# A change to a kernel

A Trainium2 kernel in raw Bass for eight cores. Each change is traced through the code before it is run; then its result is given, and at the end why.

## The inputs

The reference program's inputs, by name, type and shape, before any split over the cores:

~~~text
L0_attn_h_t: float32 [4, 1024, 128]
L0_attn_W_DQ: float32 [128, 32]
L0_attn_b_DQ: float32 [32]
L0_attn_W_UQ: float32 [32, 1024]
L0_attn_b_UQ: float32 [1024]
L0_attn_W_DKV: float32 [128, 32]
L0_attn_b_DKV: float32 [32]
L0_attn_W_UK: float32 [32, 1024]
L0_attn_b_UK: float32 [1024]
L0_attn_W_UV: float32 [32, 1024]
L0_attn_b_UV: float32 [1024]
L0_attn_W_QR: float32 [32, 256]
L0_attn_b_QR: float32 [256]
L0_attn_W_KR: float32 [128, 32]
L0_attn_b_KR: float32 [32]
L0_attn_W_O: float32 [1024, 128]
L0_attn_b_O: float32 [128]
L0_ffn_wqkv: float32 [2, 128, 1536]
L0_ffn_q_scale: float32 [2, 64]
L0_ffn_k_scale: float32 [2, 64]
L0_ffn_wo: float32 [2, 512, 128]
L0_ffn_ln_g: float32 [2, 128]
L0_ffn_ln_b: float32 [2, 128]
L0_ffn_w1: float32 [2, 128, 682]
L0_ffn_b1: float32 [2, 682]
L0_ffn_w2: float32 [2, 341, 128]
L0_ffn_b2: float32 [2, 128]
L0_c: float32 [4, 128]
L0_wmod: float32 [128, 768]
~~~

## The kernel

This version passes the check below. Parts that the changes do not touch are left out, as marked.

~~~python
from contextlib import ExitStack
import numpy as np
import concourse.bass as bass
from concourse import mybir
ALU = mybir.AluOpType
ACT = mybir.ActivationFunctionType
AX = mybir.AxisListType
F32 = mybir.dt.float32
F16 = mybir.dt.float16
BF16 = mybir.dt.bfloat16
P = 128
B, S, D = 4, 1024, 128
NCORES = 8
T, NT = 116, 5
NQ = T * NT
# ... lines 16 to 21 left out
H, DK, DC, DR = 8, 128, 32, 32
LAT = DC + DR
QK_SCALE = float(DK + DR) ** -0.5
# ... lines 25 to 30 left out
QQ = NQ // 4
STACK = P // DC
NQB = 3
SPLIT = 3 * DC
DEPTH, LH, LD, WIN = 2, 8, 64, 64
HALO = DEPTH * (WIN + 2)
assert OWN + TR * NR == S and NQ == OWN + LEAD and 2 * OWN + LEAD >= S + HALO and TOKENS == OWN + WIN
INNER = LH * LD
PAIRS = LH // 2
LOC_SCALE = 8.0
HID = D * 4 * 2 // 3
FC = 3
FCW = [P, P, HID - 2 * P]
# ... lines 44 to 50 stand in the diff
    at, n = {}, 0
    for name, width in widths.items():
        at[name] = (n, width)
        n += width
    return at, n
EARLY, EARLY_W = columns(ident=P, ct=1, wcols=2 * D, wdown=P + SPLIT, bkv=1, bq=1, bv=DC, flag=1)
MLA_QK, MLA_QK_W = columns(uq=(DC + 1) * H, uk=DC * H)
MLA_VO, MLA_VO_W = columns(uv=(DC + 1) * H, o=D * H)
FFN, FFN_W = columns(wqkv=3 * INNER, qs=LD, ks=LD, wo=PAIRS * D, w1=2 * FPAD, b1=2 * FC, lng=1, lnb=1, w2=FC * D)
def wait(eng, sem, n):
    if n > 0:
        eng.wait_ge(sem, n)
class Bank:
    def __init__(self, ctx, nc, g, name, width=BANK):
        self.data = ctx.enter_context(nc.psum_tensor(name, [P, width], F32))
        self.full, self.free = g.sem(f"{name}_full"), g.sem(f"{name}_free")
# ... lines 67 to 70 left out
    def wait_free(self, pe, key):
        wait(pe, self.free, self.turns[key][1])
    def wait_full(self, eng, key, part=0):
        eng.wait_ge(self.full, self.turns[key][0] + part)
    def wait_read(self, eng, key, but=0):
        eng.wait_ge(self.free, self.turns[key][2] - but)
# ... lines 77 to 79 left out
def latent_keys(nc, g):
    with ExitStack() as ctx:
        sb, sem = g.sba, g.sem
# ... lines 83 to 102 left out
        x_in = [sem("x_own_in"), sem("x_rest_in")]
        early_in, mla_in, rows_in = sem("early_in"), sem("mla_qk_in"), sem("rows_in")
        exp_c, den = sb("exp_c", [P, 1]), sb("den", [P, 2])
        exp_done, silu_step, mod_mm, mod_ev = sem("exp_c_done"), sem("silu_step"), sem("mod_mm"), sem("mod_ev")
        stat_done, var_ln, rstd_raw, rstd_step, xn_done = (sem(n) for n in ("stat_done", "var_ln", "rstd_raw", "rstd_step", "xn_done"))
        xT_mm, hT_done, k_mm, cq_mm = (sem(n) for n in ("xT_mm", "hT_done", "k_mm", "cq_mm"))
        cq_hi, wq_mm, wq_hi, eps_set = (sem(n) for n in ("cq_hi", "wq_mm", "wq_hi", "eps_set"))
        g.k_mm = k_mm
        ones_set, thrice = sem("ones_set"), sem("thrice")
# ... lines 112 to 129 left out
        def _(pool):
            fills = [(g.k2[LAT:P, :], 0.0), (g.k2[LAT:LAT + 1, :], 1.0), (g.q2[LAT:P, :, :], 0.0)]
            fills += [(part, 0.0) for part in (g.hT[LD:P, :, 0:1], g.gT[LD:P, :, 0:1], g.kT[:, :, :, 0:WIN], g.v_mix[0:WIN, 0, :])]
# ... lines 133 to 138 left out
            pool.tensor_scalar(g.edge[:, :], ident, ec("flag")[:, 0:1], None, ALU.mult).then_inc(g.filled, 1)
        @block.vector
        def _(dve):
# ... lines 142 to 153 left out
            def deviations(k):
# ... lines 155 to 159 left out
                dve.scalar_tensor_tensor(out=half, in0=raw, scalar=-0.5, in1=raw, op0=ALU.mult, op1=ALU.mult).then_inc(rstd_step, 1)
                dve.wait_ge(rstd_step, 3 * k + 1)
                dve.tensor_tensor(prod, half, var, ALU.mult).then_inc(rstd_step, 1)
                dve.wait_ge(rstd_step, 3 * k + 2)
                dve.scalar_tensor_tensor(out=rstd[:, cols], in0=prod, scalar=1.5, in1=raw, op0=ALU.add, op1=ALU.mult).then_inc(rstd_step, 1)
            def modulation():
# ... lines 166 to 170 left out
                dve.tensor_tensor(g.silu_c[:, :], ec("ct"), den[:, 1:2], ALU.mult).then_inc(silu_step, 1)
            def normalise(k):
                dve.wait_ge(rstd_step, 3 * k + 3)
                for i in GROUPS[k]:
                    dve.tensor_scalar(xn[rows(i), i, :], x(i), mv[rows(i), i, 0:1], rstd[rows(i), i:i + 1],
                                      ALU.subtract, ALU.mult).then_inc(xn_done, 1)
            def query_weights():
                for n, full in enumerate((bank_wq[2 * DC:SPLIT, 0:H * DC].rearrange("p (h c) -> p h c", h=H), wqr[2 * DC:SPLIT])):
                    dve.wait_ge(wq_hi, n + 1)
                    for c in (n * DC, LAT + n * DC):
                        low = g.wq[2 * DC:SPLIT, :, c:c + DC]
                        dve.scalar_tensor_tensor(out=low, in0=full, scalar=QK_SCALE, in1=low, op0=ALU.mult, op1=ALU.subtract).then_inc(g.wq_lo, 1)
# ... lines 183 to 188 left out
            def modulation_operand():
                dve.wait_ge(silu_step, 3)
                dve.tensor_scalar(g.silu_cb[:, :], g.ones[:, :], g.silu_c[:, 0:1], None, ALU.mult).then_inc(g.cb_done, 1)
# ... lines 192 to 202 left out
        def _(act):
            act.preload_act_table_set(EXP_LN)
            def modulation():
                act.wait_ge(early_in, 16)
                act.activation(exp_c[:, :], ec("ct"), ACT.Exp, scale=-1.0).then_inc(exp_done, 1)
            def deviations(k):
# ... lines 209 to 211 left out
                act.activation(lnv[:, cols], mv[:, cols, 1], ACT.Ln, bias=g.eps[:, 0:1]).then_inc(var_ln, 1)
                act.wait_ge(var_ln, k + 1)
                act.activation(newton[:, 1, cols], lnv[:, cols], ACT.Exp, scale=-0.5).then_inc(rstd_raw, 1)
            def modulation_columns():
                act.wait_ge(mod_mm, 1)
                act.activation(mod_cols[:, :], bank_wq[:, BANK - 2:BANK], ACT.Identity)
                act.activation(scale1[:, :], bank_wq[:, BANK - 1:BANK], ACT.Identity, bias=1.0).then_inc(mod_ev, 1)
            def modulate(n, cols, bank, turned):
                act.wait_ge(xT_mm, turned)
                act.wait_ge(mod_ev, 1)
                act.activation(hT[:, cols], bank[:, 0:cols.stop - cols.start], ACT.Identity, bias=mod_cols[:, 0:1],
                               scale=scale1[:, 0:1]).then_inc(hT_done, 1)
            def repeat_weights():
                act.wait_ge(mla_in, 16)
                act.activation(wuq3[:, :, :].rearrange("p h (n c) -> p h n c", c=DC), wuq[:, :, None, 0:DC].to_broadcast([P, H, SPLIT // DC, DC]),
                               ACT.Identity).then_inc(thrice, 1)
            def absorbed():
                act.wait_ge(wq_mm, 1)
                act.wait_ge(rows_in, 32)
                for n, full in enumerate((bank_wq[0:SPLIT, 0:H * DC].rearrange("p (h c) -> p h c", h=H), wqr)):
                    act.activation(both(n), full[:, :, None, :].to_broadcast([SPLIT, H, 2, DC]), ACT.Identity, scale=QK_SCALE).then_inc(wq_hi, 1)
                for c in (0, LAT):
                    act.activation(g.bq[c:c + DC, :], bank_wq[0:DC, H * DC:H * DC + H], ACT.Identity, scale=QK_SCALE)
                    bias = act.activation(g.bq[c + DC:c + LAT, :], bqr[c + DC:c + LAT, :], ACT.Identity, scale=QK_SCALE)
                bias.then_inc(g.bq_set, 1)
            def queries():
                for j in range(2):
                    act.wait_ge(cq_mm, j + 1)
                    act.activation(g.cq[:, QDOWN[j]], bank_cq[j][0:SPLIT, 0:QDOWN[j].stop - QDOWN[j].start], ACT.Identity,
                                   bias=ec("bq")[0:SPLIT, :]).then_inc(cq_hi, 1)
# ... lines 242 to 295 left out
HEAD_AT = dict(
# ... lines 297 to 308 left out
    divide=((30.53,), (33.92,), (45.11,), (52.53,), (69.64,), (83.77,), (100.97,), (108.09,)))
# ... lines 310 to 312 left out
OTHER_AT = dict(
# ... lines 314 to 329 left out
    bias=-18.20)
# ... lines 331 to 333 left out
def head_order():
    out = []
    put = lambda at, name, *which: out.append((at, len(out), name, which))
    for name, heads in HEAD_AT.items():
        for u, times in enumerate(heads):
            for i, at in enumerate(times):
                if name in ("query", "rows", "place", "invert", "divide"):
# ... lines 341 to 350 left out
def latent_heads(nc, g):
    with ExitStack() as ctx:
        sb, sem = g.sba, g.sem
# ... lines 354 to 359 left out
        bank_s, bank_o = (s0, s1), (o0, o1)
# ... lines 361 to 365 left out
        neg_max = sb("neg_max", [P, 2, NT], F16)
# ... lines 367 to 369 left out
        sums, inverse, o_stack = sb("sums", [P, 2, 2, NQ]), sb("inverse", [P, QQ]), sb("o_stack", [P, H // STACK, NQ])
        mc = lambda n, w: g.mla[:, MLA_VO[n][0]:MLA_VO[n][0] + MLA_VO[n][1]].rearrange("p (h w) -> p h w", w=w)
        wuv, wout = mc("uv", DC + 1), mc("o", D)
        bank_wov, bank_mod, bank_bias = bank_s[0][:, 0:H // STACK * D], bank_s[1], bank_s[0][:, BANK // 2:BANK // 2 + D]
        bank_last = (None, *bank_s)
        gain = sb("gain", [P, DEPTH, 2, LD])
        stats = sb("stats2", [P, LT, 6])
        lnv, raw, var, half, prod = (sb(n, [P, LT]) for n in ("lnv2", "raw2", "var2", "half2", "prod2"))
        centred = sem("centred")
        stat_done, var_ln, rstd_raw, rstd_step, val_mm, val_ev = (sem(n) for n in ("stat2", "var_ln2", "rstd_raw2", "rstd_step2", "val_mm", "val_ev"))
        q_hi, bias_done = sem("q_hi"), sem("bias_done")
        s_mm, exp_done, pv_mm, sum_mm, sum_step = (sem(n) for n in ("s_mm", "exp_done", "pv_mm", "sum_mm", "sum_step"))
        ident_set = sem("ident_set")
        inverted, divided, last_mm, last_add = (sem(n) for n in ("inverted", "divided", "last_mm", "last_add"))
        bias_gated, x_biased, wov_gated, gain_done = (sem(n) for n in ("bias_gated", "x_biased", "wov_gated", "gain_done"))
        mod_mm, wov_mm, bias_mm, mod_ev, wov_ev, gate_step, gated = (
            sem(n) for n in ("mod_rows_mm", "wov_mm", "bias_mm", "mod_rows_ev", "wov_ev", "gate_step", "gated"))
# ... lines 387 to 391 left out
        adds, added = 0, {}
        for u in range(H):
            for part in SUMS[u]:
                for t in part:
                    if len(part) > 1:
                        added[u * KT + t] = adds + max(t - part.start, 1)
# ... lines 398 to 411 left out
        def _(pe):
# ... lines 413 to 433 left out
            def max_rows(u):
# ... lines 435 to 441 left out
                for t in range(NT):
                    row = LAT + 32 * (t // 4)
                    mm = pe.matmul(pair.data[row:row + 1, (t % 4) * T:(t % 4 + 1) * T], neg_max[0:T, u % 2, t:t + 1], ident_h[0:T, 0:T],
                                   start=True, stop=True)
                mm.then_inc(pair.full, 1)
            def scores(u, c):
# ... lines 448 to 457 left out
                wait(pe, exp_done, n - NSB + 1)
                half, tile = CHUNKS[c]
                cols = QSPLIT[1 if tile is None else 0]
                for i, t in enumerate(range(half * REST, (half + 1) * REST) if tile is None else (tile,)):
                    out = bank_s[n % NSB][:, i * T:(i + 1) * T] if tile is None else bank_s[n % NSB][:, 0:4 * T]
# ... lines 463 to 465 left out
            def values(u, t):
                if t == 0:
                    wait(pe, divided, u + 1 - NOB)
# ... lines 469 to 474 left out
            def sum_weights(u, n):
                part = SUMS[u][n]
                if len(part) > 1:
                    pe.wait_ge(sum_step, added[u * KT + part[-1]])
                else:
                    pe.wait_ge(exp_done, u * NCH + chunk_of[part[0]] + 1)
                of = sums[:, u % 2, n, :] if len(part) > 1 else probs[:, part[0], :]
# ... lines 482 to 484 left out
                if n == len(SUMS[u]) - 1:
                    mm.then_inc(sum_mm, 1)
                    if u == H - 1:
                        keep_warm(pe, g, bank_s[0], 9)
# ... lines 489 to 520 left out
            def absorb_bias():
# ... lines 522 to 524 left out
                for h in range(H):
                    mm = pe.matmul(bank_bias, wuv[:, h, DC:DC + 1].to_broadcast([P, P]), wout[:, h, :], start=(h == 0), stop=(h == H - 1))
                mm.then_inc(bias_mm, 1)
            run(dict(score=scores, weigh=values, max=max_scores, query=queries, rows=max_rows, sum=sum_weights, output=output,
                     values=latent_values, rows0=lambda: modulation_rows((0, 1)), rows1=lambda: modulation_rows((2, 3)),
                     absorb0=lambda: absorb_values(range(0, H // 2)), absorb1=lambda: absorb_values(range(H // 2, H)),
                     bias=absorb_bias))
        @block.scalar
        def _(act):
            def high_keys(j):
                act.wait_ge(g.k_mm, j + 1)
                act.activation(g.k1[:, j * BANK:(j + 1) * BANK], g.bank_k[j][:, :], ACT.Identity, bias=bkv).then_inc(g.k_hi, 1)
            def upper_keys():
                act.wait_ge(g.k_mm, 2)
                act.activation(g.k3[LAT:P, :], g.bank_k[1][LAT:P, :], ACT.Identity, bias=bkv[LAT:P, :]).then_inc(g.k3_done, 1)
            def key_copies(j):
                act.wait_ge(g.k_mm, j + 1)
                act.activation(g.k2[0:LAT, j * BANK:(j + 1) * BANK], g.bank_k[j][0:LAT, :], ACT.Identity, bias=bkv[0:LAT, :]).then_inc(g.k2_done, 1)
            def query_hi(u, j):
# ... lines 544 to 547 left out
                act.activation(q1[:, u % NQB, QSPLIT[j]], pair.data[:, j * BANK:j * BANK + width(j)], ACT.Identity, bias=g.bq[:, u:u + 1]).then_inc(q_hi, 1)
            def exps(u, c):
# ... lines 550 to 553 left out
                if u >= 1:
                    before = (u - 1) * KT + tiles[-1]
                    act.wait_ge(pv_mm, max(WEIGH_TURN[u - 1, t] for t in tiles))
                    wait(act, sum_step, max(added.get(before - i, 0) for i in range(len(tiles) + 1)))
                    if any(len(part) == 1 and part[0] in tiles for part in SUMS[u - 1]):
                        act.wait_ge(sum_mm, u)
                if tile is None:
                    out, of = probs[:, tiles[0]:tiles[-1] + 1, QSPLIT[1]], bank_s[n % NSB][:, 0:4 * T].rearrange("p (t n) -> p t n", n=T)
                else:
                    out, of = probs[:, tile, QSPLIT[0]], bank_s[n % NSB][:, 0:4 * T]
# ... lines 564 to 580 left out
            def deviations(i):
                tiles = slice(PARTS[LAST][i].start, PARTS[LAST][i].stop)
                act.wait_ge(stat_done, 2 * tiles.stop)
                act.activation(lnv[:, tiles], g.mv2[:, tiles, 1], ACT.Ln, bias=g.eps[:, 0:1]).then_inc(var_ln, 1)
                act.wait_ge(var_ln, i + 1)
                act.activation(raw[:, tiles], lnv[:, tiles], ACT.Exp, scale=-0.5).then_inc(rstd_raw, 1)
# ... lines 587 to 589 left out
        def _(dve):
# ... lines 591 to 604 left out
            def maximum(u, t):
                pair = pair_of["max", u, t]
                pair.wait_full(dve, ("max", u, t))
                dve.tensor_reduce(neg_max[0:T, u % 2, t:t + 1], pair.data[0:T, :], AX.X, ALU.max, negate=True).then_inc(pair.free, 1)
            def invert(u):
                dve.wait_ge(sum_mm, u + 1)
                wait(dve, divided, u)
                dve.reciprocal(inverse[:, :], bank_o[u % NOB][:, sum_part]).then_inc(inverted, 1)
            def divide(u):
                dve.wait_ge(inverted, u + 1)
                head = slice(u % STACK * DC, (u % STACK + 1) * DC)
                for j in range(4):
                    rows = slice(DC * j, DC * (j + 1))
                    div = dve.tensor_tensor(o_stack[head, u // STACK, j * QQ:(j + 1) * QQ], bank_o[u % NOB][rows, o_part], inverse[rows, :], ALU.mult)
# ... lines 619 to 632 left out
            def rows_of(i):
# ... lines 634 to 647 left out
                for t in part:
                    dve.scalar_tensor_tensor(out=g.r[:, t, :], in0=g.x[:, t, :], scalar=g.mv2[:, t, 0:1], in1=g.mod[:, 2, :],
                                             op0=ALU.subtract, op1=ALU.mult).then_inc(centred, 1)
                dve.wait_ge(rstd_raw, i + 1)
                dve.scalar_tensor_tensor(out=half[:, tiles], in0=raw[:, tiles], scalar=-0.5, in1=raw[:, tiles], op0=ALU.mult, op1=ALU.mult).then_inc(rstd_step, 1)
                dve.wait_ge(rstd_step, 3 * i + 1)
                dve.tensor_tensor(prod[:, tiles], half[:, tiles], var[:, tiles], ALU.mult).then_inc(rstd_step, 1)
                dve.wait_ge(rstd_step, 3 * i + 2)
                dve.scalar_tensor_tensor(out=g.rstd2[:, tiles], in0=prod[:, tiles], scalar=1.5, in1=raw[:, tiles], op0=ALU.add, op1=ALU.mult).then_inc(rstd_step, 1)
                dve.wait_ge(rstd_step, 3 * i + 3)
                for t in part:
                    dve.wait_ge(centred, t + 1)
                    dve.scalar_tensor_tensor(out=g.r[:, t, :], in0=g.r[:, t, :], scalar=g.rstd2[:, t:t + 1], in1=g.mod[:, 1, :],
                                             op0=ALU.mult, op1=ALU.add).then_inc(g.rows_ready, 1)
            def latent_values():
                dve.wait_ge(val_mm, 1)
                dve.tensor_tensor(g.val[:, :, 0:DC], bank_o[0][:, 0:KT * DC].rearrange("p (t c) -> p t c", c=DC),
                                  bv[:, None, :].to_broadcast([P, KT, DC]), ALU.add).then_inc(val_ev, 1)
            def bias():
# ... lines 667 to 669 left out
            run(dict(low0=lambda: low_keys(0), low1=lambda: low_keys(1), query_lo=query_lo, reduce=maximum, bias_add=bias, values_out=latent_values,
                     invert=invert, divide=divide, add=lambda stack, i: add_output(stack, i) if stack < LAST else None))
# ... lines 672 to 674 left out
        def _(pool):
            def gate(n):
# ... lines 677 to 679 left out
                pool.tensor_scalar(sgn[:, :], row, 0.0, 2.0, ALU.is_ge, ALU.mult).then_inc(gate_step, 1)
# ... lines 681 to 683 left out
                pool.tensor_tensor(mag[:, :], sgn[:, :], row, ALU.mult).then_inc(gate_step, 1)
# ... lines 685 to 687 left out
                pool.tensor_tensor(row, sgn[:, :], mag[:, :], ALU.mult).then_inc(gate_step, 1)
# ... lines 689 to 694 left out
            def gate_output():
# ... lines 696 to 698 left out
                pool.tensor_tensor(g.wov[:, :, :], g.wov[:, :, :], g.mod[:, 0:1, :].to_broadcast([P, H // STACK, D]), ALU.mult).then_inc(wov_gated, 1)
                pool.tensor_tensor(bias_g[:, :], out_bias[:, :], g.mod[:, 0, :], ALU.mult).then_inc(bias_gated, 1)
                pool.wait_ge(bias_gated, 1)
                pool.tensor_tensor(g.x[:, :, :], g.x[:, :, :], bias_g[:, None, :].to_broadcast([P, LT, D]), ALU.add).then_inc(x_biased, 1)
            def gains():
                pool.wait_ge(g.ffn_in, 16 * (DEPTH + 3))
                for l in range(DEPTH):
                    for i, n in enumerate(("qs", "ks")):
                        pool.tensor_scalar(gain[:, l, i, :], g.ffn_col(l, n), (LOC_SCALE, 1.0)[i], None, ALU.mult).then_inc(gain_done, 1)
                pool.wait_ge(gain_done, 2 * DEPTH)
            def rotary_cos(l, i):
                pool.tensor_tensor(g.rope_l[:, l, :, i, :], g.rope[:, :, i, :], gain[:, l, i:i + 1, :].to_broadcast([P, LT, LD]), ALU.mult)
            def rotary_sin(l, i):
                half = LD // 2
                for j in range(2):
                    to, of = slice(j * half, (j + 1) * half), slice((1 - j) * half, (2 - j) * half)
                    pool.tensor_tensor(g.rope_l[:, l, :, 2 + i, to], g.rope[:, :, 2 + i, to],
                                       gain[:, l, i:i + 1, of].to_broadcast([P, LT, half]), ALU.mult).then_inc(g.prepared, 1)
            def gate_down():
                w2 = g.ffn_col(DEPTH - 1, "w2").rearrange("p (c d) -> p c d", d=D)
                pool.tensor_tensor(w2, w2, g.mod[:, 3:4, :].to_broadcast([P, FC, D]), ALU.mult).then_inc(g.prepared, 1)
# ... lines 720 to 728 left out
            for u in range(H):
                if u >= 2:
                    pool.wait_ge(sum_mm, u - 1)
                for n, part in enumerate(SUMS[u]):
                    for t in part[1:]:
                        pool.wait_ge(exp_done, u * NCH + chunk_of[t] + 1)
                        wait(pool, sum_step, steps)
                        before = probs[:, t - 1, :] if t == part[1] else sums[:, u % 2, n, :]
                        pool.tensor_tensor(sums[:, u % 2, n, :], before, probs[:, t, :], ALU.add).then_inc(sum_step, 1)
# ... lines 738 to 740 left out
TILE_AT = dict(
    q=(0.83, 7.47, 12.79, 20.34, 26.50, 51.53, 73.32, 78.55, 93.09, 100.09),
    k=(-0.11, 9.43, 12.65, 24.55, 31.84, 55.65, 75.98, 82.56, 93.95, 103.54),
    v=(6.65, 10.56, 14.37, 26.23, 38.50, 58.54, 77.85, 86.12, 97.77, 102.48),
    q_out=(1.70, 6.64, 15.99, 24.71, 29.43, 54.00, 73.79, 80.20, 97.60, 101.07),
    k_out=(3.57, 8.23, 14.58, 25.40, 32.62, 54.05, 74.57, 83.40, 98.89, 109.53),
    v_out=(4.92, 11.83, 19.66, 27.85, 40.99, 64.71, 78.52, 89.32, 99.24, 110.14),
    rot_q=(2.46, 8.77, 15.68, 23.45, 32.99, 53.97, 75.96, 82.43, 97.18, 101.29),
    rot_k=(4.18, 10.70, 17.75, 24.93, 37.31, 55.78, 77.56, 84.83, 98.70, 109.76),
    sin_q=(-13.04, 15.96, 26.02, 35.77, 41.60, 55.13, 75.32, 84.14, 96.98, 103.81),
    sin_k=(4.53, 10.54, 12.36, 32.77, 46.42, 57.67, 78.20, 85.41, 97.85, 107.96),
    add_q=(7.01, 18.15, 27.70, 38.17, 44.78, 57.36, 79.67, 84.88, 98.23, 107.16),
    add_k=(9.62, 16.84, 25.69, 36.54, 48.57, 58.58, 79.86, 91.29, 101.34, 110.37),
# ... lines 754 to 760 stand in the diff
    qT_out=(11.03, 27.09, 30.74, 40.88, 52.38, 66.33, 85.86, 91.10, 111.92, 114.40),
    kT_out=(13.95, 20.11, 30.79, 45.17, 53.43, 65.87, 84.33, 93.48, 108.15, 115.84),
    score=(13.66, 26.22, 32.63, 46.43, 57.21, 65.24, 88.13, 95.72, 111.90, 116.56),
    weigh=(26.65, 35.97, 44.43, 59.05, 70.52, 80.31, 102.75, 108.74, 121.99, 125.78),
    o_out=(32.64, 37.63, 48.21, 62.06, 71.03, 81.39, 108.23, 113.31, 124.21, 130.89),
    proj=(34.44, 40.77, 48.29, 64.87, 71.54, 82.32, 111.10, 112.08, 125.56, 127.53),
    x_out=(34.76, 44.25, 49.47, 69.25, 72.92, 84.60, 113.08, 113.38, 124.54, 129.41),
# ... lines 768 to 773 stand in the diff
    turn=((21.03, 25.72), (30.80, 34.01), (40.34, 42.26), (54.41, 57.42), (60.17, 65.74), (72.43, 76.06), (96.02, 100.07), (103.04, 103.58), (118.76, 119.83), (122.48, 125.13)),
    turn_out=((22.97, 24.02), (33.54, 34.72), (41.58, 45.12), (54.01, 59.33), (62.72, 67.40), (72.97, 78.59), (97.55, 99.83), (103.98, 106.68), (119.32, 121.47), (123.32, 124.47)))
GROUP_AT = dict(
    turn_x=(38.07, 50.71, 75.04, 93.17, 112.40, 128.53),
    turn_x_out=(36.85, 52.64, 74.18, 94.42, 115.69, 133.40),
    turn_x_shift=(36.13, 51.44, 73.87, 94.93, 113.58, 130.76),
    mean=(39.36, 52.32, 76.93, 95.51, 116.33, 128.92),
    cen=(38.98, 55.68, 76.78, 95.33, 116.20, 131.66),
    cen2=(38.39, 55.03, 75.73, 98.78, 119.65, 134.01),
    var=(39.87, 57.60, 77.61, 96.75, 118.89, 132.07),
    rstd=(40.40, 55.80, 78.21, 99.18, 120.83, 135.60),
    hn=(43.32, 60.63, 80.08, 99.85, 122.04, 132.18),
    down=(49.73, 71.31, 90.63, 111.04, 133.25, 140.91),
# ... lines 787 to 798 left out
SHIFT_AT = dict(
    shift=(7.60, 9.90),
    shift_add=(7.90, 11.80))
HIDDEN_GROUPS = [[(0,), (1, 2), (3, 4)], [(0,), (1, 2), (3, 4)]]
class Tile:
    def __init__(self, n):
        self.n, self.l, self.t, self.two = n, n // LT, n % LT, n % 2
# ... lines 806 to 846 left out
        for i, at in enumerate(times):
            put(at, name, i + 1)
    return [(name, which) for _, _, name, which in sorted(out)]
def local_layers(nc, g):
    with ExitStack() as ctx:
        sb = lambda n, s, d=F32: ctx.enter_context(nc.sbuf_tensor(f"local_{n}", s, d))
        sem = lambda n: g.sem(f"local_{n}")
        ident = g.early[:, 0:P]
        sc1, a0, bank_f, sc0, bank_t, bank_p, a1, bank_o = (Bank(ctx, nc, g, f"bank_{n}") for n in ("sc1", "a0", "f", "sc0", "t", "p", "a1", "ol"))
        bank_a, bank_s = (a0, a1), (sc0, sc1)
        hT, gT, kT, v_now, v_mix, mean_w, hid, edge = g.hT, g.gT, g.kT, g.v_now, g.v_mix, g.mean_w, g.hid, g.edge
        qk, sq = sb("qk", [P, 2, 2, LH, LD]), sb("sq", [P, 2, 2, LH, LD])
        ssq, lnq, rinv_raw = sb("ssq", [P, 2, 2, LH]), sb("lnq", [P, 2 * LH]), sb("rinv_raw", [P, 2, 2, LH])
# ... lines 860 to 866 stand in the diff
        cen, cen2, lnv, rstd, hn = (sb(n, [P, W]) for n in ("cen", "cen2", "lnv", "rstd", "hn"))
        gated = sb("gated", [P, D])
# ... lines 869 to 878 stand in the diff
        col = g.ffn_col
        wqkv, w1, b1 = (lambda l: col(l, "wqkv")), (lambda l: col(l, "w1")), (lambda l: col(l, "b1"))
        wo = lambda l: col(l, "wo").rearrange("p (c d) -> p c d", d=D)
        w2 = lambda l: col(l, "w2").rearrange("p (c d) -> p c d", d=D)
        flat = lambda a: a.rearrange("p h d -> p (h d)")
        grid = lambda a: a.rearrange("p (c n) -> p c n", c=PAIRS)
        stages_in_order = local_order()
        a_of, a_uses = {}, 0
        f_of = {}
        for grp in GROUPS:
            last = grp is GROUPS[-1]
            for name in ("turn_x", "mean", "var"):
                f_of[name, grp.m] = bank_t if last else bank_f
            for n in range(len(grp.shares)):
                f_of["up", grp.m, n] = (bank_t, bank_s[0])[n % 2] if last else bank_f
            f_of["down", grp.m] = bank_s[1] if last else bank_f
        for name, which in stages_in_order:
# ... lines 896 to 899 left out
            elif name in ("qT", "kT"):
                bank_t.use((name, which[0].n), 1)
            elif name == "score":
                for h in range(2):
                    bank_s[h].use(which[0].n, 1)
# ... lines 905 to 927 left out
        def _(pe):
# ... lines 929 to 941 left out
                    f_of["down", LOAD_AFTER[i]].wait_read(pe, ("down", LOAD_AFTER[i]))
                bank_f.wait_free(pe, ("load", i))
                turn_rows(bank_f, tiles)
            def project(t, name, columns):
                bank = a_of[name, t.n]
                bank_f.wait_read(pe, ("load", LOAD_OF[t.n]))
                bank.wait_free(pe, (name, t.n))
                pe.matmul(bank.data[:, :], hT[:, t.l, t.own], wqkv(t.l)[:, columns * INNER:(columns + 1) * INNER],
                          start=True, stop=True).then_inc(bank.full, 1)
            def shift(l):
                pe.wait_ge(g.ffn_in, 16 * (DEPTH + 3))
                bank_f.wait_free(pe, ("shift", l))
                for c in range(2 * FC):
# ... lines 955 to 961 stand in the diff
                mm.then_inc(bank_t.full, 1)
            def score(t):
                bank_t.wait_read(pe, ("qT", t.n))
                bank_t.wait_read(pe, ("kT", t.n))
                for h in range(2):
                    bank_s[h].wait_free(pe, t.n)
                    pe.matmul(grid(bank_s[h].data[:, :]), g.ident_bf[:, :], g.mask[:, min(t.t, 1):min(t.t, 1) + 1, :].to_broadcast([P, PAIRS, P]),
                              start=True, stop=False)
                for p in range(PAIRS):
                    for w in range(2):
                        for h in range(2):
                            dims = slice(h * LD, (h + 1) * LD)
                            mm = pe.matmul(bank_s[h].data[w * WIN:(w + 1) * WIN, p * P:(p + 1) * P], qT[dims, t.two, p, w * WIN:(w + 1) * WIN],
                                           kT[dims, t.l, p, t.keys[w]], start=False, stop=(p == PAIRS - 1))
                            if p == PAIRS - 1 and w == 1:
                                mm.then_inc(bank_s[h].full, 1)
            def turn(t, h):
                pe.wait_ge(p_norm[h], t.n + 1)
                bank_p.wait_free(pe, (t.n, h))
                for p in range(PAIRS):
                    mm = pe.transpose(bank_p.data[:, p * P:(p + 1) * P], probs[:, t.two, h, p, :], ident)
                mm.then_inc(bank_p.full, 1)
            def weigh(t):
# ... lines 985 to 987 left out
                pe.wait_ge(v_shift[t.two], 32 * (t.n // 2 + 1))
                bank_o.wait_free(pe, t.n)
                for p in range(PAIRS):
                    for w, value in enumerate((v_mix, v_now)):
                        for h in range(2):
                            head = slice((2 * p + h) * LD, (2 * p + h + 1) * LD)
                            mm = pe.matmul(bank_o.data[h * LD:(h + 1) * LD, p * P + w * WIN:p * P + (w + 1) * WIN], value[:, t.n % NV, head],
                                           pT[:, t.two, h, p, w * WIN:(w + 1) * WIN], start=True, stop=True)
                mm.then_inc(bank_o.full, 1)
            def proj(t):
# ... lines 998 to 1000 left out
                for c in range(PAIRS):
                    mm = pe.matmul(bank.data[:, 0:D], oT[:, t.two, c, :], wo(t.l)[:, c, :], start=(c == 0), stop=(c == PAIRS - 1))
# ... lines 1003 to 1018 left out
            def up(grp, i):
# ... lines 1020 to 1022 left out
                for n, (side, c) in enumerate(grp.shares[i]):
                    at = (c + FC * side) * P
                    mm = pe.matmul(bank.data[:, n * grp.w:(n + 1) * grp.w], w1(grp.l)[:, at:at + P], hn[:, 0:grp.w], start=True, stop=True)
# ... lines 1026 to 1052 left out
            run(dict(load=warm_after(load, 2), q=lambda t: project(t, "q", 0), k=lambda t: project(t, "k", 1), v=warm_after(lambda t: project(t, "v", 2), 2),
                     qT=warm_after(lambda t: turn_heads(t, "qT", 0), 4), kT=warm_after(lambda t: turn_heads(t, "kT", 1), 3), shift=warm_shift, score=warm_score, turn=turn,
                     weigh=weigh, proj=proj, turn_x=warm_after(turn_x, 3), mean=warm_after(mean, 3), var=warm_after(var, 5), up=up, down=down))
        @block.scalar
        def _(act):
            def load_out(i):
# ... lines 1059 to 1061 left out
                act.activation(hT[0:LD, l, tiles[0] * P:tiles[0] * P + n], bank_f.data[0:LD, 0:n], ACT.Identity).then_inc(bank_f.free, 1)
            def copy_out(t, name, i):
                bank = a_of[name, t.n]
                bank.wait_full(act, (name, t.n))
                wait(act, sin_done[i], (t.n - 1) * 2)
                wait(act, ssq_raw[i], t.n - 1)
                act.activation(flat(qk[:, t.two, i]), bank.data[:, :], ACT.Identity).then_inc(copied[i], 1)
                act.activation(flat(sq[:, t.two, i]), bank.data[:, :], ACT.Square).then_inc(bank.free, 1)
# ... lines 1070 to 1073 left out
                act.activation(v_now[:, t.n % NV, :], bank.data[:, :], ACT.Identity).then_inc(bank.free, 1)
            def rnorm(t):
                act.wait_ge(ssq_done, t.n + 1)
                wait(act, rinv_raw_done, t.n)
                act.activation(lnq[:, :], ssq[:, t.two].rearrange("p i h -> p (i h)"), ACT.Ln, scale=float(2 ** LN_SHIFT)).then_inc(ln_done, 1)
                act.wait_ge(ln_done, t.n + 1)
                wait(act, newton_step, (t.n - 1) * 3)
                act.activation(rinv_raw[:, t.two].rearrange("p i h -> p (i h)"), lnq[:, :], ACT.Exp, scale=-0.5, bias=g.ln_shift[:, 0:1]).then_inc(rinv_raw_done, 1)
            def qT_out(t):
                bank_t.wait_full(act, ("qT", t.n))
                if t.n >= 2:
                    for h in range(2):
                        bank_s[h].wait_full(act, t.n - 2)
# ... lines 1087 to 1099 stand in the diff
                if t.n >= 2:
                    a_of["proj", t.n - 2].wait_full(act, ("proj", t.n - 2))
                act.activation(flat(oT[:, t.two]), bank_o.data[:, :], ACT.Identity).then_inc(bank_o.free, 1)
            def turn_x_out(grp):
                bank = f_of["turn_x", grp.m]
                bank.wait_full(act, ("turn_x", grp.m))
                act.activation(gT[0:LD, grp.l, grp.own], bank.data[0:LD, 0:grp.w], ACT.Identity).then_inc(bank.free, 1)
            def cen2_(grp):
                bank = f_of["mean", grp.m]
                bank.wait_read(act, ("mean", grp.m))
                act.activation(cen2[:, 0:grp.w], cen[:, 0:grp.w], ACT.Square).then_inc(sq_done, 1)
            def rstd_(grp):
                bank = f_of["var", grp.m]
                bank.wait_full(act, ("var", grp.m))
                act.activation(lnv[:, 0:grp.w], bank.data[:, 0:grp.w], ACT.Ln, bias=g.eps[:, 0:1]).then_inc(bank.free, 1)
                bank.wait_read(act, ("var", grp.m))
                act.activation(rstd[:, 0:grp.w], lnv[:, 0:grp.w], ACT.Exp, scale=-0.5).then_inc(rstd_done, 1)
            def gelu(grp, i):
# ... lines 1118 to 1122 left out
                for n, c in gates:
                    bank.wait_full(act, ("up", grp.m, i))
                    act.activation(gel[:, c, 0:grp.w], bank.data[:, n * grp.w:(n + 1) * grp.w], ACT.Gelu,
                                   bias=b1(grp.l)[:, FC + c:FC + c + 1]).then_inc(bank.free, 1)
# ... lines 1127 to 1131 left out
        def _(dve):
            def load_shift(i):
# ... lines 1134 to 1136 left out
                dve.tensor_copy(hT[LD:P, l, at:at + n], bank_f.data[LD:P, 0:n]).then_inc(bank_f.free, 1)
            def rotate(t, name, i):
# ... lines 1139 to 1142 left out
                dve.tensor_tensor(rot[:, t.two, i], bank.data[:, :].rearrange("p (h d) -> p h d", d=LD),
                                  g.rope_l[:, t.l, t.t:t.t + 1, i, :].to_broadcast([P, LH, LD]), ALU.mult).then_inc(bank.free, 1)
                wait(dve, ln_done, t.n - 1)
                dve.tensor_reduce(ssq[:, t.two, i, :], sq[:, t.two, i], AX.X, ALU.add).then_inc(ssq_raw[i], 1)
            def sum_k(t):
                for i in range(2):
                    dve.wait_ge(ssq_raw[i], t.n + 1)
                dve.tensor_scalar(ssq[:, t.two], ssq[:, t.two], NORM_FLOOR2, None, ALU.max).then_inc(ssq_done, 1)
            def newton_(t):
                both = lambda a: a.rearrange("p i h -> p (i h)")
                raw, half, prod = both(rinv_raw[:, t.two]), newton[:, 0, :], newton[:, 1, :]
                dve.wait_ge(rinv_raw_done, t.n + 1)
                dve.scalar_tensor_tensor(out=half, in0=raw, scalar=-0.5, in1=raw, op0=ALU.mult, op1=ALU.mult).then_inc(newton_step, 1)
# ... lines 1156 to 1168 stand in the diff
            def maximum(t, h):
                bank = bank_s[h]
                bank.wait_full(dve, t.n)
# ... lines 1172 to 1177 stand in the diff
                dve.reciprocal(rsum[:, t.two, h, :], sums[:, t.two, h, :]).then_inc(rsum_done[h], 1)
            def turn_out(t, h):
                bank_p.wait_full(dve, (t.n, h))
                weighed(dve, t.n - 2)
                dve.tensor_copy(flat(pT[:, t.two, h]), bank_p.data[:, :]).then_inc(bank_p.free, 1)
            def x_out(t):
                bank = a_of["proj", t.n]
                bank.wait_full(dve, ("proj", t.n))
                dve.tensor_tensor(g.r[:, t.t, :], g.r[:, t.t, :], bank.data[:, 0:D], ALU.add).then_inc(bank.free, 1)
            def turn_x_shift(grp):
                bank = f_of["turn_x", grp.m]
                bank.wait_full(dve, ("turn_x", grp.m))
                dve.tensor_copy(gT[LD:P, grp.l, grp.own.start + 1:grp.own.stop + 1], bank.data[LD:P, 0:grp.w]).then_inc(bank.free, 1)
            def shift_add(l):
                bank_f.wait_full(dve, ("shift", l))
                dve.tensor_tensor(b1(l), bank_f.data[:, 0:2 * FC], b1(l), ALU.add).then_inc(bank_f.free, 1)
            def cen_(grp):
                bank = f_of["mean", grp.m]
                bank.wait_full(dve, ("mean", grp.m))
                dve.tensor_tensor(cen[:, 0:grp.w], gT[:, grp.l, grp.own], bank.data[:, 0:grp.w], ALU.subtract).then_inc(bank.free, 1)
            def hn_(grp):
# ... lines 1199 to 1202 left out
                dve.scalar_tensor_tensor(out=hn[:, 0:grp.w], in0=cen[:, 0:grp.w], scalar=col(grp.l, "lng"), in1=rstd[:, 0:grp.w],
                                         op0=ALU.mult, op1=ALU.mult).then_inc(hn_done, 1)
            def hidden(grp, i):
                bank = f_of["up", grp.m, i]
                values = [(n, c) for n, (side, c) in enumerate(grp.shares[i]) if side == 0]
                if values:
# ... lines 1209 to 1215 left out
                        bank.wait_read(dve, ("up", grp.m, i), but=len(values))
                    for n, c in values:
                        w = FCW[c]
                        dve.scalar_tensor_tensor(out=hid[0:w, c, 0:grp.w], in0=bank.data[0:w, n * grp.w:(n + 1) * grp.w], scalar=b1(grp.l)[0:w, c:c + 1],
                                                 in1=gel[0:w, c, 0:grp.w], op0=ALU.add, op1=ALU.mult).then_inc(bank.free, 1)
            def r_out(grp):
                bank = f_of["down", grp.m]
                tiles = slice(grp.tiles[0], grp.tiles[-1] + 1)
                y = bank.data[:, 0:len(grp.tiles) * D].rearrange("p (t d) -> p t d", d=D)
                bank.wait_full(dve, ("down", grp.m))
                rows = g.r if grp.l + 1 < DEPTH else g.x
                if grp.l + 1 == DEPTH:
# ... lines 1228 to 1234 stand in the diff
            half = LD // 2
            def sin(t, i):
                pool.wait_ge(copied[i], t.n + 1)
                wait(pool, added_done[i], t.n - 1)
                for j in range(2):
                    to, of = slice(j * half, (j + 1) * half), slice((1 - j) * half, (2 - j) * half)
                    pool.tensor_tensor(rot_sin[:, t.two, i, :, to], qk[:, t.two, i, :, of],
                                       g.rope_l[:, t.l, t.t:t.t + 1, 2 + i, to].to_broadcast([P, LH, half]), ALU.mult).then_inc(sin_done[i], 1)
            def add(t, name, i):
# ... lines 1244 to 1253 stand in the diff
            def gate_x(t):
                if t.l + 1 == DEPTH:
                    a_of["proj", t.n].wait_read(pool, ("proj", t.n))
                    wait(pool, z_done, t.t)
                    pool.tensor_tensor(gated[:, :], g.r[:, t.t, :], g.mod[:, 3, :], ALU.mult).then_inc(z_scaled, 1)
# ... lines 1259 to 1265 stand in the diff
                here, after = t.n % NV, (t.n + 1) % NV
                a_of["v", t.n].wait_read(sp, ("v", t.n))
                weighed(sp, t.n + 1 - NV)
                sp.dma_start(v_mix[WIN:P, here, :], v_now[0:WIN, here, :]).then_inc(v_shift[t.two], 16)
                sp.dma_start(v_mix[0:WIN, after, :], v_now[WIN:P, here, :]).then_inc(v_shift[t.two], 16)
            def send(grp):
                f_of["down", grp.m].wait_read(sp, ("down", grp.m))
                for t in grp.tiles:
                    rows, to = (slice(P - WIN, P), 0) if t == 0 else (slice(0, P), t * P - WIN)
                    sp.dma_start(g.d["out"][to:to + rows.stop - rows.start], g.x[rows, t, :]).then_inc(out_sent, 16)
            for n in range(DEPTH * LT):
                shift_values(Tile(n))
# ... lines 1278 to 1283 left out
def adaln_block(nc, d):
    g = Shared()
    g.d = d
    with ExitStack() as ctx:
        sb = lambda n, s, dt=F32: ctx.enter_context(nc.sbuf_tensor(n, s, dt))
# ... lines 1289 to 1291 left out
        g.rope, g.rope_l = sb("rope", [P, LT, 4, LD]), sb("rope_l", [P, DEPTH, LT, 4, LD])
# ... lines 1293 to 1298 left out
        g.kT = sb("kT", [P, DEPTH, PAIRS, WIN + TOKENS])
        g.v_now, g.v_mix = sb("v_now", [P, NV, INNER]), sb("v_mix", [P, NV, INNER])
        g.edge, g.mean_w, g.hid = sb("edge", [P, P]), sb("mean_w", [P, P]), sb("hid", [P, FC, GROUP_W])
        g.sem = lambda n: ctx.enter_context(nc.semaphore(n))
        g.mla_in, g.ffn_in, g.filled, g.prepared, g.rows_ready = (g.sem(n) for n in ("mla_vo_in", "ffn_in", "filled", "prepared", "rows_ready"))
        g.wq_lo, g.cq_lo, g.k_lo, g.k2_done, g.k3_done = (g.sem(n) for n in ("wq_lo", "cq_lo", "k_lo", "k2_done", "k3_done"))
        g.k_hi, g.bq_set, g.cb_done = (g.sem(n) for n in ("k_hi", "bq_set", "cb_done"))
        g.block = ctx.enter_context(nc.Block())
        with ExitStack() as attention:
            sba = g.sba = lambda n, s, dt=F32: attention.enter_context(nc.sbuf_tensor(n, s, dt))
# ... lines 1309 to 1317 left out
def constants(start):
    half = np.arange(0, LD, 2, dtype=np.float32)
    inv_freq = (1.0 / np.float32(10000.0) ** (half / LD)).astype(np.float32)
    t = np.arange(start - WIN, start + OWN, dtype=np.float32)
    freqs = np.concatenate([t[:, None] * inv_freq] * 2, axis=1)
    base = (half + np.float32(0.4 * LD)) / np.float32(1.4 * LD)
    power = (t - S // 2) / np.float32(WIN // 2)
    scale = np.concatenate([base[None, :] ** power[:, None]] * 2, axis=1).astype(np.float32)
    sign = np.where(np.arange(LD) < LD // 2, np.float32(-1), np.float32(1))
    cos, sin = np.cos(freqs), np.sin(freqs) * sign
    rope = np.stack([cos * scale, cos / scale, sin * scale, sin / scale], axis=1).astype(np.float32)
    rope = np.ascontiguousarray(rope.reshape(LT, P, 4, LD).transpose(1, 0, 2, 3))
# ... lines 1330 to 1333 left out
    mask = np.stack([np.where(seen & ((key >= first_key) | (n > 0)), 0.0, MASKED) for n in range(2)], axis=1)
    flag = ((np.arange(P) >= WIN - (LEAD if start > 0 else 0)) * 1.0).astype(np.float32)
    return rope, mask, flag
def kernel(**inputs):
# ... lines 1338 to 1358 left out
    def layer(l):
# ... lines 1360 to 1362 left out
        return cat(ff["wqkv"][l], np.tile(ff["q_scale"][l], (P, 1)), np.tile(ff["k_scale"][l], (P, 1)),
                   ff["wo"][l].reshape(PAIRS, P, D).transpose(1, 0, 2).reshape(P, -1), w1, b1.reshape(2 * FC, P).T,
# ... lines 1365 to 1386 left out
~~~

## The check

Each version is built for the chip and then run in the instruction-level simulator with its race detector on. The run must end, and the outputs must be finite and agree with the reference within bounds. A version can fail by a data race, a semaphore race, a deadlock, NaN or inf, wrong values, a read of memory that it has not written, or a refusal by the build. The simulator fills memory that was never written with NaN and refuses most reads of bytes that still belong to an earlier tile. The race detector takes semaphore waits and drains, with what follows from them, as order. Queue order serves between TensorE's matmuls and transposes, except in the row-tile case below; on another engine it does not order a compute instruction's write after an earlier compute instruction's read, whatever the distance. It also counts as data races, when nothing orders them, two engines on one PSUM bank and 32-partition quadrant, reads included; two matmuls from different row tiles of one tiling mode into one bank and quadrant; and two Pool instructions in which different Q7 cores both read or both write the same 16 partitions, the cores being counted from each operand's start partition. A wait on an engine's compute instruction covers its earlier compute instructions. Most reads of SBUF or PSUM bytes last written under another tensor's name are refused, padding included.

## Change 1, to the kernel above

~~~diff
--- before.py
+++ after.py
@@ -44,7 +44,7 @@
 FPAD = FC * P
 NORM_FLOOR2 = 1e-24
 LN_SHIFT = 20
-MASKED = -1e30
+MASKED = -1e25
 NV = 3
 EXP_LN = "natural_log_exp_and_others"
 def columns(**widths):
@@ -754,7 +754,6 @@
     sum_k=(7.07, 11.29, 19.36, 27.12, 38.56, 58.71, 77.64, 88.32, 100.66, 110.93),
     rnorm=(8.02, 13.02, 19.04, 27.23, 38.22, 59.92, 79.43, 88.65, 104.20, 112.12),
     newton=(8.33, 13.63, 22.16, 29.06, 40.03, 61.83, 81.44, 88.66, 104.64, 112.83),
-    norm_q=(9.33, 22.09, 29.07, 38.49, 44.83, 60.48, 80.78, 88.11, 106.95, 110.17),
     norm_k=(13.31, 18.63, 28.11, 42.87, 50.84, 62.43, 82.79, 92.99, 105.50, 114.29),
     qT=(11.12, 24.25, 29.71, 41.44, 50.34, 63.99, 85.99, 90.76, 110.32, 113.93),
     kT=(13.51, 15.66, 27.25, 43.83, 51.79, 61.45, 82.80, 91.34, 107.41, 114.00),
@@ -768,6 +767,7 @@
     gate_x=(36.46, 36.70, 42.29, 72.37, 77.42, 91.71, 115.89, 116.94, 125.66, 126.43))
 HALF_AT = dict(
     maximum=((17.60, 18.77), (26.47, 27.27), (34.71, 35.83), (45.94, 46.66), (58.16, 58.18), (66.85, 69.12), (89.84, 90.56), (97.50, 98.61), (112.93, 113.57), (118.67, 119.67)),
+    scale=((17.63, 18.80), (26.50, 27.30), (34.74, 35.86), (45.97, 46.69), (58.19, 58.21), (66.88, 69.15), (89.87, 90.59), (97.53, 98.64), (112.96, 113.60), (118.70, 119.70)),
     exp=((16.52, 17.89), (27.10, 28.00), (34.33, 34.34), (48.41, 49.19), (58.47, 59.89), (68.17, 72.82), (89.96, 94.08), (100.79, 101.36), (114.05, 118.17), (120.48, 121.56)),
     divide=((18.02, 22.28), (29.08, 32.14), (37.78, 40.32), (49.42, 51.24), (60.22, 60.72), (69.37, 72.70), (93.23, 94.86), (100.28, 102.74), (114.34, 118.88), (121.03, 122.43)),
     share=((23.18, 23.31), (30.38, 34.26), (38.78, 39.11), (51.00, 57.26), (59.52, 65.10), (67.98, 73.21), (93.03, 96.27), (103.90, 104.78), (110.94, 122.19), (122.33, 123.43)),
@@ -860,7 +860,7 @@
         newton, rinv = sb("newton", [P, 2, 2 * LH]), sb("rinv", [P, 2, 2, LH])
         rot, rot_sin = sb("rot", [P, 2, 2, LH, LD]), sb("rot_sin", [P, 2, 2, LH, LD])
         qT = sb("qT", [P, 2, PAIRS, P])
-        neg_max, sums, rsum = (sb(n, [P, 2, 2, PAIRS]) for n in ("neg_max", "sums", "rsum"))
+        neg_max, shift_max, sums, rsum = (sb(n, [P, 2, 2, PAIRS]) for n in ("neg_max", "shift_max", "sums", "rsum"))
         probs, pT = sb("probs", [P, 2, 2, PAIRS, P]), sb("pT", [P, 2, 2, PAIRS, P])
         oT = sb("oT", [P, 2, PAIRS, P])
         W = GROUP_W
@@ -869,10 +869,12 @@
         gel = sb("gel", [P, FC, W])
         v_shift = [sem(f"v_shift{i}") for i in range(2)]
         of_qk = lambda n: [sem(f"{n}_{i}") for i in "qk"]
-        copied, cos_done, sin_done, added_done, ssq_raw, unit_done = (of_qk(n) for n in ("copied", "cos_done", "sin_done", "added", "ssq_raw", "unit_done"))
+        copied, cos_done, sin_done, added_done, ssq_raw = (of_qk(n) for n in ("copied", "cos_done", "sin_done", "added", "ssq_raw"))
+        k_unit = sem("k_unit")
+        q_norm = lambda t, h: rinv[:, t.two, 0, :].rearrange("p (c s) -> p s c", s=2)[:, h, :]
         ssq_done, ln_done, rinv_raw_done, newton_step = (sem(n) for n in ("ssq_done", "ln_done", "rinv_raw_done", "newton_step"))
         of_half = lambda n: [sem(f"{n}{h}") for h in range(2)]
-        max_done, rsum_done, p_norm = (of_half(n) for n in ("max_done", "rsum_done", "p_norm"))
+        max_done, max_scaled, rsum_done, p_norm = (of_half(n) for n in ("max_done", "max_scaled", "rsum_done", "p_norm"))
         z_scaled, z_done = (sem(n) for n in ("z_scaled", "z_done"))
         sq_done, rstd_done, hn_done = (sem(n) for n in ("sq_done", "rstd_done", "hn_done"))
         out_sent = sem("out_sent")
@@ -955,7 +957,10 @@
                     mm = pe.matmul(bank_f.data[:, c:c + 1], w1(l)[:, c * P:(c + 1) * P], col(l, "lnb"), start=True, stop=True)
                 mm.then_inc(bank_f.full, 1)
             def turn_heads(t, name, i):
-                pe.wait_ge(unit_done[i], t.n + 1)
+                if name == "qT":
+                    pe.wait_ge(added_done[0], t.n + 1)
+                else:
+                    pe.wait_ge(k_unit, t.n + 1)
                 bank_t.wait_free(pe, (name, t.n))
                 for c in range(PAIRS):
                     mm = pe.transpose(bank_t.data[:, c * P:(c + 1) * P], flat(rot[:, t.two, i])[:, c * P:(c + 1) * P], ident)
@@ -1087,13 +1092,13 @@
                 act.activation(qT[:, t.two], grid(bank_t.data[:, :]), ACT.Identity).then_inc(bank_t.free, 1)
             def exp(t, h):
                 bank = bank_s[h]
-                act.wait_ge(max_done[h], t.n + 1)
+                act.wait_ge(max_scaled[h], t.n + 1)
                 if t.n >= 2:
                     bank_p.wait_full(act, (t.n - 2, h))
                 wait(act, rsum_done[h], t.n - 1)
                 for p in range(PAIRS):
                     ex = act.activation(probs[:, t.two, h, p, :], bank.data[:, p * P:(p + 1) * P], ACT.Exp,
-                                        bias=neg_max[:, t.two, h, p:p + 1], accum_out=sums[:, t.two, h, p:p + 1])
+                                        scale=q_norm(t, h)[:, p:p + 1], bias=shift_max[:, t.two, h, p:p + 1], accum_out=sums[:, t.two, h, p:p + 1])
                 ex.then_inc(bank.free, 1)
             def o_out(t):
                 bank_o.wait_full(act, t.n)
@@ -1156,13 +1161,15 @@
                 dve.wait_ge(newton_step, t.n * 3 + 1)
                 dve.tensor_tensor(prod, half, both(ssq[:, t.two]), ALU.mult).then_inc(newton_step, 1)
                 dve.wait_ge(newton_step, t.n * 3 + 2)
-                wait(dve, unit_done[0], t.n - 1)
+                if t.n >= 2:
+                    for h in range(2):
+                        bank_s[h].wait_read(dve, t.n - 2)
                 dve.scalar_tensor_tensor(out=both(rinv[:, t.two]), in0=prod, scalar=1.5, in1=raw, op0=ALU.add, op1=ALU.mult).then_inc(newton_step, 1)
             def norm_k(t):
                 dve.wait_ge(newton_step, t.n * 3 + 3)
                 dve.wait_ge(added_done[1], t.n + 1)
                 dve.tensor_tensor(rot[:, t.two, 1], rot[:, t.two, 1], rinv[:, t.two, 1, :, None].to_broadcast([P, LH, LD]),
-                                  ALU.mult).then_inc(unit_done[1], 1)
+                                  ALU.mult).then_inc(k_unit, 1)
             def kT_out(t):
                 bank_t.wait_full(dve, ("kT", t.n))
                 dve.tensor_copy(kT[:, t.l, :, WIN + t.own.start:WIN + t.own.stop], grid(bank_t.data[:, :])).then_inc(bank_t.free, 1)
@@ -1172,6 +1179,9 @@
                 if t.n >= 2:
                     bank.wait_read(dve, t.n - 2)
                 dve.tensor_reduce(neg_max[:, t.two, h, :], grid(bank.data[:, :]), AX.X, ALU.max, negate=True).then_inc(max_done[h], 1)
+            def scale_max(t, h):
+                dve.wait_ge(max_done[h], t.n + 1)
+                dve.tensor_tensor(shift_max[:, t.two, h, :], neg_max[:, t.two, h, :], q_norm(t, h), ALU.mult).then_inc(max_scaled[h], 1)
             def divide(t, h):
                 bank_s[h].wait_read(dve, t.n)
                 wait(dve, p_norm[h], t.n - 1)
@@ -1228,7 +1238,7 @@
                     dve.wait_ge(z_done, grp.tiles[-1] + 1)
                 dve.tensor_tensor(rows[:, tiles, :], rows[:, tiles, :], y, ALU.add).then_inc(bank.free, 1)
             run(dict(rows=g.rows_of, load_shift=load_shift, rot_q=lambda t: rotate(t, "q", 0), rot_k=lambda t: rotate(t, "k", 1), sum_k=sum_k, newton=newton_, norm_k=norm_k,
-                     kT_out=kT_out, maximum=maximum, divide=divide, turn_out=turn_out, x_out=x_out, turn_x_shift=turn_x_shift, cen=cen_, hn=hn_, shift_add=shift_add,
+                     kT_out=kT_out, maximum=maximum, scale=scale_max, divide=divide, turn_out=turn_out, x_out=x_out, turn_x_shift=turn_x_shift, cen=cen_, hn=hn_, shift_add=shift_add,
                      hidden=hidden, r_out=r_out))
         @block.gpsimd
         def _(pool):
@@ -1244,10 +1254,6 @@
                 pool.wait_ge(sin_done[i], t.n * 2 + 2)
                 a_of[name, t.n].wait_read(pool, (name, t.n))
                 pool.tensor_tensor(flat(rot[:, t.two, i]), flat(rot[:, t.two, i]), flat(rot_sin[:, t.two, i]), ALU.add).then_inc(added_done[i], 1)
-            def norm_q(t):
-                pool.wait_ge(added_done[0], t.n + 1)
-                pool.wait_ge(newton_step, t.n * 3 + 3)
-                pool.tensor_tensor(rot[:, t.two, 0], rot[:, t.two, 0], rinv[:, t.two, 0, :, None].to_broadcast([P, LH, LD]), ALU.mult).then_inc(unit_done[0], 1)
             def share(t, h):
                 pool.wait_ge(rsum_done[h], t.n + 1)
                 pool.tensor_tensor(probs[:, t.two, h], probs[:, t.two, h], rsum[:, t.two, h, :, None].to_broadcast([P, PAIRS, P]), ALU.mult).then_inc(p_norm[h], 1)
@@ -1259,7 +1265,7 @@
                     pool.wait_ge(z_scaled, t.t + 1)
                     pool.tensor_tensor(g.x[:, t.t, :], g.x[:, t.t, :], gated[:, :], ALU.add).then_inc(z_done, 1)
             run(dict(sin_q=lambda t: sin(t, 0), add_q=lambda t: add(t, "q", 0), sin_k=lambda t: sin(t, 1), add_k=lambda t: add(t, "k", 1),
-                     norm_q=norm_q, share=share, gate_x=gate_x))
+                     share=share, gate_x=gate_x))
         @block.sync
         def _(sp):
             def shift_values(t):
~~~

### Trace

1. Hunks, in order.
- `MASKED` goes from -1e30 to -1e25 (mask operand of the score banks).
- `norm_q` times leave `TILE_AT`; `scale` times enter `HALF_AT`, 0.03 after each `maximum`.
- `shift_max` joins as [P, 2, 2, PAIRS] F32.
- `unit_done` (two semaphores) becomes `k_unit`; the view `q_norm` over `rinv` and two `max_scaled` semaphores appear.
- `turn_heads` for qT waits `added_done[0]`; for kT it waits `k_unit`.
- `exp` waits `max_scaled[h]` and takes `scale=q_norm`, `bias=shift_max`.
- `newton_` waits for both score banks of tile t-2 before writing `rinv`.
- `norm_k` increments `k_unit`.
- `scale_max` is added on Vector and its table; `norm_q` leaves Pool and its table.

2. Is the head index right? `rinv[:, two, 0, :]` has 8 heads, viewed as (c s) with s=2. For h=0 this selects heads 0, 2, 4, 6; for h=1, heads 1, 3, 5, 7. `score` for pair p uses partitions `h*LD:(h+1)*LD` of `qT[:, two, p]`, which is head 2p+h after transposing the flat 512 columns in 128-column blocks. `q_norm(t,h)[:, p:p+1]` is therefore head 2p+h. The score row is `w*WIN + i`, the query token, and the `rinv` partition is the same token. Both match.

3. Is the algebra right? Previously the bank held rinv*q·k + mask; now it holds q·k + mask, with keys still normalised by `norm_k`. `rinv` is positive, so the row maximum commutes with it. `neg_max*rinv` is -max*rinv, and ACT computes rinv*x - rinv*max. The accumulator still sums the shares that `divide` inverts. Ordinary rows are equivalent.

4. Can the mask overflow? A zero query row has its sum raised to 1e-24, so `rinv` is near 1e12. The product -1e25*1e12 = -1e37 lies below fp32's limit of 3.4e38 in magnitude. With -1e30 it would have been -1e42, so the first hunk closes that. For normal q norms of 1 to 100 the masked argument is -1e23 or lower, whose exponential is 0.

5. What about a row whose keys are all masked? There x = max = -1e25, and the result is fma(x, s, -round(x*s)). The Trainium skill's page on ScalarE Activation LUTs says the affine is one fused operation with a single rounding, so a residue of up to half an ulp of the product remains, which is enormous at 1e24 or more. If the product is rounded first, the result is exactly 0. Whether any such row exists depends on `first_key`, in the left-out lines 1330 to 1333. The printed lines do not show one; a row that sees its own key in the seen half is safe. This stays a residual risk.

6. Operands: `scale` and `bias` are both [P,1] fp32 pointers from SBUF, as in `modulate`. `scale_max` has two SBUF inputs [128,4] starting at partition 0, and its output starts there too. Nothing illegal. `shift_max` is 2*2*4*4 = 64 bytes per partition, and one semaphore is added net.

7. Is `rinv` ready for `scale_max(t,h)`? It waits `max_done[h] >= t.n+1`. `maximum` waits for the full score bank, `score` needs `("kT", t.n)` read, and kT needs `k_unit >= t.n+1`. `norm_k` increments that only after waiting `newton_step >= 3t+3`. For t=0 this is 3, for t=5 it is 18, for t=9 it is 30. Ordered. `exp` waits `max_scaled`, so its reads of `rinv` and `shift_max` follow.

8. Is `rinv` overwritten too early? `newton_(t)` writes slot t%2, last read by `norm_k(t-2)`, `scale_max(t-2, h)` and `exp(t-2, h)` for h=0,1. The loop waits `bank_s[h].wait_read(dve, t.n - 2)` for both halves. The last `ex` of exp increments `bank.free`; waiting on it covers the earlier ACT instructions. `exp` had waited `max_scaled[h]`, which covers `scale_max`, and the chain through the scores covers `norm_k`. At t=2 the waits cover tile 0; at t=9, tile 7. Closed.

9. `neg_max` and `shift_max` reuse: `maximum(t,h)` waits `bank.wait_read(dve, t.n - 2)`, which means exp(t-2,h) is done, hence `scale_max(t-2,h)` too. `scale_max(t,h)` writes `shift_max` later on the same engine, after that wait. Its reading of `neg_max` follows `max_done`. Both directions are ordered.

10. Does the new wait in `newton_` deadlock? On Vector, `scale(t-2, 1)` must precede `newton(t)`:
- t=2: 18.80 < 22.16.
- t=3: 27.30 < 29.06.
- t=4: 35.86 < 40.03.
- t=5: 46.69 < 61.83.
- t=6: 58.21 < 81.44.
- t=9: 98.64 < 112.83.

On ACT, `rnorm(t)` waits `newton_step` for (t-1)*3, the steps of tiles up to t-2, so `rnorm(3)` at 27.23 before `exp(1,1)` at 28.00 needs only newton(1). On PE, `score(t-2)` precedes `kT(t)`: score(1) 26.22 < kT(3) 43.83, and score(2) 32.63 < kT(4) 51.79. No cycle closes.

11. The `scale` entries sit directly after their `maximum`: at t=4 they are 58.16, 58.18, 58.19, 58.21, so both maxima precede both scales. Each scale waits only its own half. `exp` has times earlier than `scale` (16.52), but that is another engine. The table expansion of `HALF_AT` is partly left out; `scale` has the same pair form as its neighbours.

12. Does qT read a finished `rot`? `add` increments `added_done[0]` once per tile after `rot` is summed, and PE waits t.n+1 (1, 6, 10). Removing `norm_q` leaves `add` as the last writer of the q half. The reuse wait in `rotate` stands in left-out lines 1139 to 1142, which the change leaves alone. The Pool waits that left with `norm_q` were on `added_done[0]` and `newton_step`; `share` depends on `rsum_done`, while `sin` and `add` keep their own waits.

13. PSUM: `exp` waits `max_scaled`, which follows `max_done`, so Vector's read of the score bank has finished before ACT reads it. `score` refills only after `free`, which exp increments. `scale_max` touches SBUF only. Bank turns keep their order, because the removed and added stages use no bank.

14. Newton scratch: `newton(4)` at 40.03 precedes `norm_k(3)` at 42.87. Its wait for `newton_step >= 13` implies that the third step of tile 3 is complete before `prod` is rewritten, and tile 3's own wait for 11 guards `half`. The new wait adds order only.

15. Forecast: the riskiest new access is exp's read of `rinv`, which `bank_s[h].wait_read(dve, t.n - 2)` closes against newton's rewrite. The residual doubts are a fully masked row under fused rounding and the unseen stage expansion. Neither is shown to fail, so a pass is expected.

Verdict before the run: it passes the check (chance of passing: 82 in 100).

### Result

The version passed the check.

## Why change 1 passed

A near version produced NaN or inf:

~~~text
NonfiniteError: dt.float32@bank_sc0_set:[[512, 128], [1, 128]]_scaled_and_biased has 6112 nonfinite elements, 37.3046875%
~~~

From that version to this one:

~~~diff
--- before.py
+++ after.py
@@ -45,5 +45,5 @@
 NORM_FLOOR2 = 1e-24
 LN_SHIFT = 20
-MASKED = -1e30
+MASKED = -1e25
 NV = 3
 EXP_LN = "natural_log_exp_and_others"
~~~

The riskiest place is `exp`. The query is no longer normalised before the scores. The activation now multiplies the whole score bank, mask included, by `scale=q_norm(t, h)[:, p:p+1]`. `NORM_FLOOR2 = 1e-24` lets `rinv` reach about 1e12 for a query row whose sum of squares is at or below the floor. With `MASKED = -1e30` the product would be about -1e42, beyond fp32's magnitude limit of about 3.4e38. With `MASKED = -1e25` it is about -1e37, which stays finite.

The near version differs only in that constant. Its message names `bank_sc0_set` and `_scaled_and_biased`, the value after scale and bias and before Exp. It counts 6112 nonfinite elements, which is 37.3046875% of 128 x 128 = 16384. That the elements are masked keys in rows with tiny query norms is likely, since the message names no rows.

The deciding rule is in the code and the message: the mask times the largest `rinv` must stay in fp32 range. The ScalarE skill page gives `func(scale * in + bias)`.

The passing kernel before the change scaled `rot` in `norm_q` before the mask entered the bank, and `exp` had no scale, so -1e30 was never multiplied. Reuse of `rinv` is kept safe by `bank_s[h].wait_read(dve, t.n - 2)` in `newton_`.

The trace in hindsight. The forecast was right. Step 4 decided it: it took `rinv` near 1e12 and found -1e37 finite where -1e30 would have given -1e42, which the near version's nonfinite message bears out. Steps 7 to 9 closed the new reads of `rinv` and `shift_max`. 

Steps 5, 11 and 12 leaned partly on left-out lines. The pass settles the stage expansion and the `rotate` reuse for the check. It also shows that any fully masked row did no harm there. Whether such rows exist is not printed, and rounding of such a row on the chip is not run.

To carry over. When a per-row normaliser moves from an operand to the activation's scale, after an additive mask, multiply the mask constant by the largest scale that the norm floor allows and check the product against fp32's range.
